# A change to a kernel

A Trainium2 kernel in Tile for eight cores. Each change is traced through the code before it is run; then its result is given, and at the end why.

## The reference

~~~python
import numpy as np
import jax
import jax.numpy as jnp
def _softmax(x, axis=-1):
    return jax.nn.softmax(x, axis=axis)
def _gelu(x):
    return jax.nn.gelu(x, approximate=True)
def _silu(x):
    return jax.nn.silu(x)
def _sigmoid(x):
    return jax.nn.sigmoid(x)
def _layernorm(x, axis=-1, eps=1e-5):
    m = jnp.mean(x, axis=axis, keepdims=True)
    v = jnp.var(x, axis=axis, keepdims=True)
    return (x - m) / jnp.sqrt(v + eps)
def _scatter_add(tgt, idx, src, axis=0):
    return tgt.at[idx].add(src)
def _segment_sum(src, seg, n):
    return jax.ops.segment_sum(src, seg, n)
kernel_name = 'mk_adj_preln_d1_adj_512_981dc4'
def setup_float32(seed: int = 0):
    np.random.seed(seed)
    _w = jnp.asarray
    def _rec_inputs():
        import jax
        import jax.numpy as jnp
        _gk = jax.random.key(0)
        x = 7.22e-05 + 1 * jax.random.normal(jax.random.fold_in(_gk, 1), (16, 1024, 512), jnp.float32)
        _a = jax.random.bernoulli(jax.random.fold_in(_gk, 2), 0.00390625, (16, 1024, 1024))
        _a = jnp.logical_or(_a, jnp.swapaxes(_a, -1, -2))
        _a = jnp.logical_or(_a, jnp.eye(1024, dtype=bool))
        _af = _a.astype(jnp.float32)
        _af = _af * jax.random.uniform(jax.random.fold_in(_gk, 3), (16, 1024, 1024), jnp.float32, 0.05, 1)
        adj = _af
        return x, adj
    x, adj = _rec_inputs()
    def _L0_gnn_setup():
        import jax, jax.numpy as jnp
        import numpy as np
        B, N, D = (8, 2048, 512)
        key = jax.random.key(0)
        ks = jax.random.split(key, 8)
        scale = 0.5 / np.sqrt(D)
        x = jax.random.normal(ks[0], (B, N, D), dtype=jnp.float32)
        adj = jax.random.uniform(ks[1], (B, N, N), dtype=jnp.float32)
        Wq_w = jax.random.normal(ks[2], (D, D), dtype=jnp.float32) * scale
        Wk_w = jax.random.normal(ks[3], (D, D), dtype=jnp.float32) * scale
        Wv_w = jax.random.normal(ks[4], (D, D), dtype=jnp.float32) * scale
        Wq_b = jnp.zeros((D,), dtype=jnp.float32)
        Wk_b = jnp.zeros((D,), dtype=jnp.float32)
        Wv_b = jnp.zeros((D,), dtype=jnp.float32)
        return {'x': x, 'adj': adj, 'Wq_w': Wq_w, 'Wq_b': Wq_b, 'Wk_w': Wk_w, 'Wk_b': Wk_b, 'Wv_w': Wv_w, 'Wv_b': Wv_b}
    _L0_gnn_all = _L0_gnn_setup()
    _L0_gnn_in = {k: v for k, v in _L0_gnn_all.items() if k in ('Wq_w', 'Wq_b', 'Wk_w', 'Wk_b', 'Wv_w', 'Wv_b', )}
    del _L0_gnn_all
    return {
        "x": x,
        "adj": adj,
        "L0_gnn_Wq_w": _L0_gnn_in["Wq_w"],
        "L0_gnn_Wq_b": _L0_gnn_in["Wq_b"],
        "L0_gnn_Wk_w": _L0_gnn_in["Wk_w"],
        "L0_gnn_Wk_b": _L0_gnn_in["Wk_b"],
        "L0_gnn_Wv_w": _L0_gnn_in["Wv_w"],
        "L0_gnn_Wv_b": _L0_gnn_in["Wv_b"],
    }
def reference_float32(x, adj, L0_gnn_Wq_w, L0_gnn_Wq_b, L0_gnn_Wk_w, L0_gnn_Wk_b, L0_gnn_Wv_w, L0_gnn_Wv_b):
    import jax
    import jax.numpy as jnp
    def _L0_gnn_ref(x, adj, Wq_w, Wq_b, Wk_w, Wk_b, Wv_w, Wv_b):
        import jax, jax.numpy as jnp
        import numpy as np
        B, N, D = (8, 2048, 512)
        query = jnp.einsum('bnd,od->bno', x, Wq_w) + Wq_b
        keyt = jnp.einsum('bnd,od->bno', x, Wk_w) + Wk_b
        value = jnp.einsum('bnd,od->bno', x, Wv_w) + Wv_b
        weight = jnp.einsum('bqd,bkd->bqk', query, keyt)
        weight = adj * jnp.exp(weight)
        weight = weight / jnp.sum(weight, axis=2, keepdims=True)
        return jnp.einsum('bqk,bkd->bqd', weight, value)
    h = jnp.maximum(_layernorm(x, axis=-1), 0.0)
    x = x + _L0_gnn_ref(h, adj, L0_gnn_Wq_w, L0_gnn_Wq_b, L0_gnn_Wk_w, L0_gnn_Wk_b, L0_gnn_Wv_w, L0_gnn_Wv_b)
    return x
_drawn_inputs = setup_float32
def setup_float32(seed=0):
    import zlib
    import numpy as np
    out = dict(_drawn_inputs(seed))
    spreads = {'L0_gnn_Wq_b': (0.0, 0.1), 'L0_gnn_Wk_b': (0.0, 0.1), 'L0_gnn_Wv_b': (0.0, 0.1)}
    factors = {}
    for name, (base, spread) in spreads.items():
        noise = np.random.default_rng([zlib.crc32(name.encode()), seed]).standard_normal(out[name].shape)
        drawn = base * np.exp(spread * noise) if base else spread * noise
        out[name] = jnp.asarray(drawn.astype(out[name].dtype))
    for name, factor in factors.items():
        out[name] = (out[name] * factor).astype(out[name].dtype)
    return out
def setup_inputs():
    return {k: jnp.asarray(v).astype(jnp.bfloat16) for k, v in setup_float32(0).items()}
def reference(**inputs):
    out = reference_float32(**{k: v.astype(jnp.float32) for k, v in inputs.items()})
    return jax.tree.map(lambda v: v.astype(jnp.bfloat16), out)
~~~

## The kernel

This version passes the check below.

~~~python
from concourse import mybir, bass
from concourse.libnrt import ArmIdentity
from concourse.kernels.custom_comms.operand import get_peer_info
from concourse.masks import make_identity
BF = mybir.dt.bfloat16
F32 = mybir.dt.float32
ALU = mybir.AluOpType
AF = mybir.ActivationFunctionType
ET = mybir.EngineType
N, D, EPS = 1024, 512, 1e-5
P = "L0_gnn_"
ALL = [list(range(8))]
def input_shard_spec():
    s = ("core_a", "core_b", "hbm")
    return {"x": (s, None, None), "adj": (s, None, None), P + "Wv_w": (s, None)}
def kernel(tc, ins, outs):
    nc = tc.nc
    x, adj, out = ins["x"], ins["adj"], outs[0]
    ov = out.rearrange("(r b) (t p) d -> r b t p d", r=8, p=128)
    pa = {}
    for k in range(128):
        a = ArmIdentity(k, n=128)
        pa[a.logical] = a.pa
    with (
        tc.tile_pool(name="const", bufs=1) as const,
        tc.tile_pool(name="recvp", bufs=1) as recvp,
        tc.tile_pool(name="work", bufs=2) as work,
        tc.tile_pool(name="small", bufs=4) as small,
        tc.tile_pool(name="psmm", bufs=4, space=bass.MemoryType.PSUM) as psmm,
        tc.tile_pool(name="psu", bufs=2, space=bass.MemoryType.PSUM) as psu,
        tc.tile_pool(name="psr", bufs=2, space=bass.MemoryType.PSUM) as psr,
    ):
        hrT = const.tile([128, 4, 4, 2, 4, 32], BF, name="hrT")
        warm = hrT[:].rearrange("p e c u a s -> p (e c u a s)")[:, 0:512]
        nc.vector.memset(warm, 0.0)
        ident = const.tile([128, 128], BF, name="ident")
        make_identity(nc, ident[:])
        epst = const.tile([128, 1], F32, name="epst")
        nc.vector.memset(epst[:], EPS)
        mhalf = const.tile([128, 8], F32, name="mhalf")
        nc.vector.memset(mhalf[:], -0.5)
        wq = const.tile([128, 4, D], BF, name="wq")
        wk = const.tile([128, 4, D], BF, name="wk")
        wv = const.tile([64, D], BF, name="wv")
        wvm = const.tile([128, 4, 64], BF, name="wvm")
        bq = const.tile([128, 4], BF, name="bq")
        bv = const.tile([128, D], BF, name="bv")
        x0p = [const.tile([128, 2, D], BF, name=f"x0p{g}") for g in range(4)]
        x1 = const.tile([128, 8, D], BF, name="x1")
        a4 = [[const.tile([128, 16, 256], BF, name=f"a4_{b}_{h}") for h in range(2)] for b in range(2)]
        recv = [recvp.tile([128, 7, D], BF, name=f"recv{k}") for k in range(8)]
        PAIRS = ((0, 1), (2, 3), (4, 5), (6, 7))
        def xt(b, t):
            if b == 1:
                return x1[:, t, :]
            g = next(g for g in range(4) if t in PAIRS[g])
            return x0p[g][:, PAIRS[g].index(t), :]
        xv = x.rearrange("b (t p) d -> b p t d", p=128)
        def load_x0(g):
            t = PAIRS[g][0]
            nc.sync.dma_start(x0p[g][:], xv[0, :, t:t + 2, :])
        def load_a(b, h):
            for q in range(4):
                src = adj[b, h * 512:(h + 1) * 512, q * 256:(q + 1) * 256].rearrange("(p r) c -> r p c", r=32)
                nc.sync.dma_start(a4[b][h][q * 32:(q + 1) * 32], src)
        wqv = ins[P + "Wq_w"].rearrange("(c p) d -> p c d", p=128)
        wkv = ins[P + "Wk_w"].rearrange("(c p) d -> p c d", p=128)
        load_x0(0)
        for c in range(4):
            if c == 1:
                load_x0(1)
            nc.sync.dma_start(wq[:, c, :], wqv[:, c, :])
            nc.sync.dma_start(wk[:, c, :], wkv[:, c, :])
            if c == 1:
                nc.sync.dma_start(bq[:], ins[P + "Wq_b"].rearrange("(c p) -> p c", p=128))
        nc.sync.dma_start(wv[:], ins[P + "Wv_w"][:, :])
        load_x0(2)
        load_x0(3)
        load_a(0, 0)
        nc.sync.dma_start(bv[:], ins[P + "Wv_b"][None, :].to_broadcast([128, D]))
        nc.sync.dma_start(x1[:], xv[1])
        load_a(0, 1)
        load_a(1, 0)
        load_a(1, 1)
        m = const.tile([128, 4, D], BF, name="m")
        wvt = const.tile([128, 8, 256], BF, name="wvt")
        cb = const.tile([128, 4], F32, name="cb")
        mv0 = [const.tile([128, 2, 2], F32, name=f"mv0_{g}") for g in range(4)]
        rs0 = [const.tile([128, 2], F32, name=f"rs0_{g}") for g in range(4)]
        mv1 = const.tile([128, 8, 2], F32, name="mv1")
        rs1 = const.tile([128, 8], F32, name="rs1")
        nb1 = const.tile([128, 8], F32, name="nb1")
        hT = [const.tile([128, 4, N], BF, name=f"hT{b}") for b in range(2)]
        bgd = []
        def fill(n):
            for _ in range(n):
                if bgd:
                    bgd.pop(0)()
        def dummies(n):
            ps = psu.tile([128, 512], F32, name="u")
            for _ in range(n):
                nc.tensor.matmul(ps[:], warm[:, 0:128], warm, start=True, stop=True)
        def bn0(st, g, k):
            nc.vector.bn_stats(st[:, k, :], x0p[g][:, k, :])
        def agg0(st, g):
            for k in range(2):
                nc.vector.bn_aggr(mv0[g][:, k, :], st[:, k, :])
        def sqrt0(g):
            nc.scalar.activation(rs0[g][:], mv0[g][:, :, 1], AF.Sqrt, bias=epst[:])
        def stats0(g):
            st = small.tile([128, 2, 6], F32, name="st")
            for k in range(2):
                bn0(st, g, k)
            agg0(st, g)
            sqrt0(g)
        def norm0(g):
            nc.vector.reciprocal(rs0[g][:], rs0[g][:])
            res = []
            for k in range(2):
                hn = small.tile([128, D], BF, name="hn")
                nc.vector.tensor_scalar(hn[:], x0p[g][:, k, :], mv0[g][:, k, 0:1], rs0[g][:, k:k + 1], ALU.subtract, ALU.mult)
                res.append(hn)
            return res
        def transpose_h(T, hn, dve=False, pool=None):
            hv = hT[0][:].rearrange("p c (t q s) -> p c t q s", t=8, q=4)
            ps = pool.tile([128, 4, 128], BF, name="mm" if pool is psmm else "rsum") if pool else psu.tile([128, 4, 128], BF, name="u")
            for c in range(4):
                nc.tensor.transpose(ps[:, c, :], hn[:, c * 128:(c + 1) * 128], ident[:])
            t0 = (T % 2) * 4
            dst = hv[:, :, t0:t0 + 4, T // 2, :]
            src = ps[:].rearrange("p c (t s) -> p c t s", t=4)
            if dve:
                nc.vector.tensor_scalar(dst, src, 0.0, None, ALU.max)
            else:
                nc.scalar.activation(dst, src, AF.Relu)
        def make_m(pss, ocs):
            for oc in ocs:
                for dc in range(4):
                    nc.tensor.matmul(pss[dc][:], wq[:, oc, dc * 128:(dc + 1) * 128], wk[:, oc, :], start=oc == 0, stop=oc == 3)
        def make_cb():
            ps = psr.tile([128, 4], F32, name="rsum")
            for ec in range(4):
                for oc in range(4):
                    nc.tensor.matmul(ps[:, ec:ec + 1], wk[:, oc, ec * 128:(ec + 1) * 128], bq[:, oc:oc + 1], start=oc == 0, stop=oc == 3)
            nc.scalar.copy(cb[:], ps[:])
        def make_wvt():
            ps = psu.tile([128, 4, 64], BF, name="u")
            for dc in range(4):
                nc.tensor.transpose(ps[:, dc, :], wv[:, dc * 128:(dc + 1) * 128], ident[0:64, 0:64])
            return ps
        def gather_wvt(ps):
            nc.vector.tensor_copy(wvm[:], ps[:])
            with tc.collective(replica_groups=ALL, shared_outs=[wvt[:]], sems=1, alternate_barrier_sems=True) as cc:
                cc.remote_dma_broadcast_einops(wvt[:], wvm[:].rearrange("p c o -> p (c o)"), remote_sem=cc.sems[0], repeat="R p f -> S p R f")
                cc.wait_inc(cc.sems[0], 16, acquire=[wvt[:]])
        def g_mm(b, ps, ec, i0, n):
            hv = hT[b][:].rearrange("p c (t q s) -> p c q t s", t=8, q=4)
            o = i0 % 512
            for dc in range(4):
                nc.tensor.matmul(ps[:, o:o + n], m[:, dc, ec * 128:(ec + 1) * 128], hv[:, dc, i0 // 256:(i0 + n) // 256],
                                 start=dc == 0, stop=dc == 3)
        def g_out(gT, ps, ec, ib):
            nc.scalar.activation(gT[:, ec, ib * 512:(ib + 1) * 512], ps[:], AF.Identity, bias=cb[:, ec:ec + 1])
        def make_g(b, gT, ib, nf=0, ecs=range(4)):
            for ec in ecs:
                ps = psmm.tile([128, 512], F32, name="mm")
                g_mm(b, ps, ec, ib * 512, 512)
                g_out(gT, ps, ec, ib)
                fill(nf)
        def make_v(b, v, ts, nf=0):
            for t in ts:
                ps = psmm.tile([128, D], F32, name="mm")
                for dc in range(4):
                    nc.tensor.matmul(ps[:], hT[b][:, dc, t * 128:(t + 1) * 128], wvt[:].rearrange("p r (c o) -> p c r o", c=4)[:, dc], start=dc == 0, stop=dc == 3)
                nc.scalar.copy(v[:, t, :].rearrange("p (h c) -> p h c", h=2)[:, :, 0:256], ps[:].rearrange("p (h c) -> p h c", h=2))
                fill(nf)
        def transpose_a(b, q):
            at = work.tile([128, 8, 256], BF, name="at", bufs=3)
            def one(t):
                src = a4[b][q // 2][:, (q % 2) * 8:(q % 2) * 8 + 8, t * 32:(t + 2) * 32].rearrange("p a (t s) -> p t a s", t=2)
                nc.vector.transpose(at[:, t:t + 2, :].rearrange("p t (a r) -> p t a r", r=32), src)
            for t in range(0, 8, 2):
                bgd.append(lambda t=t: one(t))
            return at
        def scores(b, gT, at, i0, n, nf=1, k=None):
            w = work.tile([128, 8, n], BF, name="w", bufs=3)
            k = k or 512 // n
            o = i0 % 256
            for t0 in range(0, 8, k):
                ps = psmm.tile([128, k, n], F32, name="mm")
                for t in range(k):
                    for dc in range(4):
                        nc.tensor.matmul(ps[:, t, :], hT[b][:, dc, (t0 + t) * 128:(t0 + t + 1) * 128], gT[:, dc, i0:i0 + n],
                                         start=dc == 0, stop=dc == 3)
                e = small.tile([128, k, n], BF, name="e", bufs=3)
                nc.scalar.activation(e[:], ps[:], AF.Exp)
                nc.vector.tensor_tensor(w[:, t0:t0 + k, :], e[:], at[:, t0:t0 + k, o:o + n], ALU.mult)
                fill(nf)
            return w
        ris = {}
        def attend_a(b, w, v, T, k=0, early=False):
            u = psu.tile([128, 257], F32, name="u")
            ri = small.tile([128, 1], F32, name="ri")
            ris[T] = ri
            if early:
                r = psmm.tile([128, 1], F32, name="mm")
            for t in range(8):
                if early and t == 6:
                    for z in range(8):
                        nc.tensor.matmul(r[:], w[:, z, :], v[:, z, 256:257], start=z == 0, stop=z == 7)
                    nc.vector.reciprocal(ri[:], r[:])
                n = 256 if early else 257
                nc.tensor.matmul(u[:, 0:n], w[:, t, k * 128:(k + 1) * 128], v[:, t, 0:n], start=t == 0, stop=t == 7)
            if not early:
                nc.vector.reciprocal(ri[:], u[:, 256:257])
            xo = xt(b, T)[:, 0:256]
            nc.vector.scalar_tensor_tensor(xo, u[:, 0:256], ri[:], xo, ALU.mult, ALU.add)
        def attend_b(b, w, v, T, k=0):
            u = psr.tile([128, 256], F32, name="rsum")
            for t in range(8):
                nc.tensor.matmul(u[:], w[:, t, k * 128:(k + 1) * 128], v[:, t, 258:514], start=t == 0, stop=t == 7)
            xo = xt(b, T)[:, 256:512]
            nc.vector.scalar_tensor_tensor(xo, u[:], ris[T][:], xo, ALU.mult, ALU.add)
        def attend(b, w, v, i0, nf=2):
            for k in range(2):
                attend_a(b, w, v, i0 // 128 + k, k)
                attend_b(b, w, v, i0 // 128 + k, k)
                fill(nf)
        def ln1():
            def st1(t):
                st = small.tile([128, 2, 6], F32, name="st")
                for k in range(2):
                    nc.vector.bn_stats(st[:, k, :], x1[:, t + k, :])
                for k in range(2):
                    nc.vector.bn_aggr(mv1[:, t + k, :], st[:, k, :])
            def rs():
                nc.gpsimd.tensor_scalar_add(rs1[:], mv1[:, :, 1], EPS)
                nc.gpsimd.tensor_tensor(rs1[:], rs1[:], mhalf[:], ALU.pow)
                nc.gpsimd.tensor_tensor(nb1[:], mv1[:, :, 0], rs1[:], ALU.mult)
                nc.gpsimd.tensor_scalar_mul(nb1[:], nb1[:], -1.0)
            for t in range(0, 8, 2):
                bgd.append(lambda t=t: st1(t))
            bgd.append(rs)
        def ln1b():
            held = {}
            def nr(t):
                hr = small.tile([128, D], BF, name="hn")
                nc.scalar.activation(hr[:], x1[:, t, :], AF.Relu, bias=nb1[:, t:t + 1], scale=rs1[:, t:t + 1])
                held[t] = hr
            def tr(t):
                nc.vector.transpose(hrT[:, :, :, t % 2, t // 2, :].rearrange("p e c s -> p c e s"),
                                    held.pop(t)[:].rearrange("p (c e s) -> p c e s", c=4, s=32))
            def step(t):
                if t < 8:
                    nr(t)
                    nc.gpsimd.tensor_tensor(x1[:, t, :], x1[:, t, :], bv[:], ALU.add)
                if t > 0:
                    tr(t - 1)
            for t in range(9):
                bgd.append(lambda t=t: step(t))
            bgd.append(shuffle)
        def shuffle():
            dst = hT[1][:].rearrange("p c (u q z) -> p (c u) q z", u=2, q=4)
            src = hrT[:].rearrange("p e c u a s -> p e (c u) (a s)")
            for q in range(4):
                for e in range(4):
                    nc.sync.dma_start(dst[e * 32:(e + 1) * 32, :, q, :], src[q * 32:(q + 1) * 32, e])
        def exchange(b, pieces):
            with tc.collective(replica_groups=ALL, sems=len(pieces), alternate_barrier_sems=True, shared_outs=[r[:] for r in recv]) as cc:
                for arm in tc.SwitchCoreId([ET.Pool, ET.SP], n=128):
                    rank = arm.logical % 8
                    base = arm.logical - rank
                    if rank == 0:
                        cc.wait_entry_barrier(synchronizes=[recv[0][:]])
                        tot = sum(bin(get_peer_info(pa[base + r], pa[base]).peer_dma_mask).count("1") for r in range(1, 8))
                        lag = {len(pieces) - 2: 2, len(pieces) - 1: 0} if len(pieces) > 8 else {}
                        own = list(pieces)
                        for s, (k, lo, hi) in enumerate(pieces):
                            for _ in range(lag.get(s, 1)):
                                ko, l, h = own.pop(0)
                                nc.sync.dma_start(ov[0, b, ko][:, l:h], xt(b, ko)[:, l:h])
                            cc.wait_inc(cc.sems[s], tot, acquire=[recv[k][:, :, lo:hi]])
                            nc.sync.dma_start(ov[1:8, b, k].rearrange("r p d -> p r d")[:, :, lo:hi], recv[k][:, :, lo:hi])
                    else:
                        to = get_peer_info(arm.pa, pa[base])
                        for s, (k, lo, hi) in enumerate(pieces):
                            cc.remote_dma(recv[k][:, rank - 1, lo:hi], xt(b, k)[:, lo:hi], remote_sem=cc.sems[s], pid=to.peer_pid,
                                          routing_id=to.peer_routing_id, dma_engine_mask=to.peer_dma_mask)
        def new_gv():
            v = work.tile([128, 8, 516], BF, name="v")
            nc.vector.memset(v[:, :, 256:258], 1.0)
            return work.tile([128, 4, N], BF, name="gT", bufs=1), v
        def add_bv0(g):
            for k in range(2):
                nc.gpsimd.tensor_tensor(x0p[g][:, k, :], x0p[g][:, k, :], bv[:], ALU.add)
        with tc.manual_schedule(engines={ET.PE, ET.DVE, ET.Activation, ET.Pool}):
            dums = small.tile([128, 1], F32, name="dums", bufs=1)
            nc.scalar.activation(dums[:], epst[:], AF.Sqrt)
            dummies(7)
            pss = []
            for dc in range(4):
                psm = psmm.tile([128, D], F32, name="mm")
                pss.append(psm)
            make_m(pss, (0, 1, 2))
            stats0(0)
            stats0(1)
            h = norm0(0) + norm0(1)
            transpose_h(0, h[0])
            transpose_h(1, h[1])
            transpose_h(2, h[2], True, psr)
            transpose_h(3, h[3], True, psr)
            make_m(pss, (3,))
            psw = make_wvt()
            st2 = small.tile([128, 2, 6], F32, name="st")
            bn0(st2, 2, 0)
            gather_wvt(psw)
            bn0(st2, 2, 1)
            agg0(st2, 2)
            for dc in range(4):
                nc.scalar.copy(m[:, dc, :], pss[dc][:])
            sqrt0(2)
            st3 = small.tile([128, 2, 6], F32, name="st")
            bn0(st3, 3, 0)
            h = norm0(2)
            bn0(st3, 3, 1)
            agg0(st3, 3)
            g0, v0 = new_gv()
            pg = []
            for ec in range(2):
                psg = psu.tile([128, 512], F32, name="u")
                pg.append(psg)
            hv = hT[0][:].rearrange("p c (t q s) -> p c q t s", t=8, q=4)
            for dc in range(4):
                for ec in range(2):
                    nc.tensor.matmul(pg[ec][:], m[:, dc, ec * 128:(ec + 1) * 128], hv[:, dc, 0:2], start=dc == 0, stop=dc == 3)
            make_cb()
            g_out(g0, pg[0], 0, 0)
            sqrt0(3)
            h += norm0(3)
            transpose_h(4, h[0], False, psmm)
            transpose_h(5, h[1], False, psmm)
            g_out(g0, pg[1], 1, 0)
            make_g(0, g0, 0, 0, (2, 3))
            transpose_h(6, h[2], True, psr)
            transpose_h(7, h[3], True, psr)
            dume = small.tile([128, 1], F32, name="dume", bufs=1)
            nc.scalar.activation(dume[:], epst[:], AF.Exp)
            ln1()
            at0 = transpose_a(0, 0)
            at1 = transpose_a(0, 1)
            pg = []
            for ec in range(2):
                psg = psu.tile([128, 512], F32, name="u")
                pg.append(psg)
                g_mm(0, psg, ec, 512, 256)
            for ec in range(2):
                g_mm(0, pg[ec], ec, 768, 256)
                g_out(g0, pg[ec], ec, 1)
                fill(3)
            make_g(0, g0, 1, 2, (2, 3))
            for g in range(4):
                add_bv0(g)
            make_v(0, v0, range(3), 1)
            ln1b()
            make_v(0, v0, range(3, 8), 1)
            w0 = scores(0, g0, at0, 0, 256, 1)
            w1 = scores(0, g0, at1, 256, 256, 1)
            at2 = transpose_a(0, 2)
            attend(0, w0, v0, 0, 2)
            fill(99)
            at3 = transpose_a(0, 3)
            w2 = scores(0, g0, at2, 512, 256, 0)
            attend(0, w1, v0, 256, 2)
            fill(99)
            w3 = scores(0, g0, at3, 768, 256)
            at0 = transpose_a(1, 0)
            attend(0, w2, v0, 512)
            fill(99)
            g1, v1 = new_gv()
            make_g(1, g1, 0)
            attend(0, w3, v0, 768)
            at1 = transpose_a(1, 1)
            make_g(1, g1, 1, 1)
            exchange(0, [(k, 0, D) for k in range(8)])
            fill(99)
            w = scores(1, g1, at0, 0, 128, 0)
            at2 = transpose_a(1, 2)
            make_v(1, v1, range(8), 1)
            attend_a(1, w, v1, 0)
            for T in range(1, 7):
                wn = scores(1, g1, (at0, at1, at2, at3 if T > 5 else None)[T // 2], T * 128, 128, 0)
                attend_b(1, w, v1, T - 1)
                w = wn
                attend_a(1, w, v1, T)
                if T == 2:
                    at3 = transpose_a(1, 3)
                fill(1)
            attend_b(1, w, v1, 6)
            w = scores(1, g1, at3, 896, 128, 0, k=2)
            attend_a(1, w, v1, 7, early=True)
            attend_b(1, w, v1, 7)
            exchange(1, [(k, 0, D) for k in range(4)] + [(k, lo, lo + 256) for k in (4, 5, 6, 7) for lo in (0, 256)])
~~~

## The check

Each version is built for the chip and then run in the instruction-level simulator with its race detector on. The run must end, and the outputs must be finite and agree with the reference within bounds. A version can fail by a data race, a semaphore race, a deadlock, NaN or inf, wrong values, a read of memory that it has not written, or a refusal by the build. The simulator fills memory that was never written with NaN and refuses most reads of bytes that still belong to an earlier tile. Tile gives a tile its slot at its first write; tiles of one tag take their slots in the order in which the code first writes them, while other ready work may be reordered; a deadlock over slots is found when the kernel is built.

## Change 1, to the kernel above

~~~diff
--- before.py
+++ after.py
@@ -12,7 +12,7 @@
 ALL = [list(range(8))]
 def input_shard_spec():
     s = ("core_a", "core_b", "hbm")
-    return {"x": (s, None, None), "adj": (s, None, None), P + "Wv_w": (s, None)}
+    return {"x": (s, None, None), "adj": (s, None, None), P + "Wk_w": (None, s[:2]), P + "Wq_w": (None, s[2])}
 def kernel(tc, ins, outs):
     nc = tc.nc
     x, adj, out = ins["x"], ins["adj"], outs[0]
@@ -39,52 +39,56 @@
         nc.vector.memset(epst[:], EPS)
         mhalf = const.tile([128, 8], F32, name="mhalf")
         nc.vector.memset(mhalf[:], -0.5)
-        wq = const.tile([128, 4, D], BF, name="wq")
-        wk = const.tile([128, 4, D], BF, name="wk")
-        wv = const.tile([64, D], BF, name="wv")
-        wvm = const.tile([128, 4, 64], BF, name="wvm")
+        wq = const.tile([128, 4, 256], BF, name="wq")
+        wk = const.tile([128, 4, 128], BF, name="wk")
+        wv = const.tile([128, 4, D], BF, name="wv")
+        msl = const.tile([128, 258], BF, name="msl")
         bq = const.tile([128, 4], BF, name="bq")
         bv = const.tile([128, D], BF, name="bv")
         x0p = [const.tile([128, 2, D], BF, name=f"x0p{g}") for g in range(4)]
         x1 = const.tile([128, 8, D], BF, name="x1")
         a4 = [[const.tile([128, 16, 256], BF, name=f"a4_{b}_{h}") for h in range(2)] for b in range(2)]
         recv = [recvp.tile([128, 7, D], BF, name=f"recv{k}") for k in range(8)]
-        PAIRS = ((0, 1), (2, 3), (4, 5), (6, 7))
+        PAIRS = ((0, 2), (4, 6), (1, 3), (5, 7))
         def xt(b, t):
             if b == 1:
                 return x1[:, t, :]
             g = next(g for g in range(4) if t in PAIRS[g])
             return x0p[g][:, PAIRS[g].index(t), :]
         xv = x.rearrange("b (t p) d -> b p t d", p=128)
+        x0v = x.rearrange("b (u w p) d -> b w p u d", w=2, p=128)
         def load_x0(g):
-            t = PAIRS[g][0]
-            nc.sync.dma_start(x0p[g][:], xv[0, :, t:t + 2, :])
-        def load_a(b, h):
+            u = 2 * (g % 2)
+            nc.sync.dma_start(x0p[g][:], x0v[0, g // 2, :, u:u + 2, :])
+        def load_a(b, h, n=1):
             for q in range(4):
                 src = adj[b, h * 512:(h + 1) * 512, q * 256:(q + 1) * 256].rearrange("(p r) c -> r p c", r=32)
-                nc.sync.dma_start(a4[b][h][q * 32:(q + 1) * 32], src)
-        wqv = ins[P + "Wq_w"].rearrange("(c p) d -> p c d", p=128)
-        wkv = ins[P + "Wk_w"].rearrange("(c p) d -> p c d", p=128)
+                for z in range(0, 16, 16 // n):
+                    nc.sync.dma_start(a4[b][h][q * 32:(q + 1) * 32, z:z + 16 // n], src[:, z:z + 16 // n])
+        wqv = ins[P + "Wq_w"].rearrange("(p c) d -> p c d", p=128)
+        wkv = ins[P + "Wk_w"].rearrange("(p c) d -> p c d", p=128)
+        wvv = ins[P + "Wv_w"].rearrange("(c p) d -> p c d", p=128)
         load_x0(0)
+        load_x0(1)
         for c in range(4):
-            if c == 1:
-                load_x0(1)
-            nc.sync.dma_start(wq[:, c, :], wqv[:, c, :])
-            nc.sync.dma_start(wk[:, c, :], wkv[:, c, :])
-            if c == 1:
-                nc.sync.dma_start(bq[:], ins[P + "Wq_b"].rearrange("(c p) -> p c", p=128))
-        nc.sync.dma_start(wv[:], ins[P + "Wv_w"][:, :])
+            nc.sync.dma_start(wv[:, c, :], wvv[:, c, :])
         load_x0(2)
+        nc.sync.dma_start(wk[:], wkv)
+        nc.sync.dma_start(bq[:], ins[P + "Wq_b"].rearrange("(p c) -> p c", p=128))
+        nc.sync.dma_start(wq[:], wqv)
         load_x0(3)
-        load_a(0, 0)
+        for t in range(0, 8):
+            nc.sync.dma_start(x1[:, t, :], xv[1, :, t, :])
+        load_a(0, 0, 2)
         nc.sync.dma_start(bv[:], ins[P + "Wv_b"][None, :].to_broadcast([128, D]))
-        nc.sync.dma_start(x1[:], xv[1])
         load_a(0, 1)
         load_a(1, 0)
         load_a(1, 1)
-        m = const.tile([128, 4, D], BF, name="m")
-        wvt = const.tile([128, 8, 256], BF, name="wvt")
+        mg = const.tile([128, 8, 258], BF, name="mg")
+        wvt = const.tile([128, 4, D], BF, name="wvt")
         cb = const.tile([128, 4], F32, name="cb")
+        nm = const.tile([128, 1], F32, name="nm")
+        ssq = const.tile([128, 1], F32, name="ssq")
         mv0 = [const.tile([128, 2, 2], F32, name=f"mv0_{g}") for g in range(4)]
         rs0 = [const.tile([128, 2], F32, name=f"rs0_{g}") for g in range(4)]
         mv1 = const.tile([128, 8, 2], F32, name="mv1")
@@ -107,12 +111,12 @@
                 nc.vector.bn_aggr(mv0[g][:, k, :], st[:, k, :])
         def sqrt0(g):
             nc.scalar.activation(rs0[g][:], mv0[g][:, :, 1], AF.Sqrt, bias=epst[:])
-        def stats0(g):
-            st = small.tile([128, 2, 6], F32, name="st")
-            for k in range(2):
-                bn0(st, g, k)
-            agg0(st, g)
-            sqrt0(g)
+        def stats_act(g, k):
+            junk = small.tile([128, D], BF, name="junk", bufs=1)
+            nc.scalar.activation(junk[:], x0p[g][:, k, :], AF.Copy, scale=-1.0 / D, accum_out=nm[:])
+            yield
+            nc.scalar.activation(junk[:], x0p[g][:, k, :], AF.Square, bias=nm[:], accum_out=ssq[:])
+            yield
         def norm0(g):
             nc.vector.reciprocal(rs0[g][:], rs0[g][:])
             res = []
@@ -133,31 +137,32 @@
                 nc.vector.tensor_scalar(dst, src, 0.0, None, ALU.max)
             else:
                 nc.scalar.activation(dst, src, AF.Relu)
-        def make_m(pss, ocs):
-            for oc in ocs:
-                for dc in range(4):
-                    nc.tensor.matmul(pss[dc][:], wq[:, oc, dc * 128:(dc + 1) * 128], wk[:, oc, :], start=oc == 0, stop=oc == 3)
-        def make_cb():
-            ps = psr.tile([128, 4], F32, name="rsum")
-            for ec in range(4):
+        def make_wvt(c):
+            ps = psmm.tile([128, 4, 128], BF, name="mm")
+            for dc in range(4):
+                nc.tensor.transpose(ps[:, dc, :], wv[:, c, dc * 128:(dc + 1) * 128], ident[:])
+            return ps
+        def make_m():
+            ps = psu.tile([128, 2, 128], F32, name="u")
+            for dc in range(2):
                 for oc in range(4):
-                    nc.tensor.matmul(ps[:, ec:ec + 1], wk[:, oc, ec * 128:(ec + 1) * 128], bq[:, oc:oc + 1], start=oc == 0, stop=oc == 3)
-            nc.scalar.copy(cb[:], ps[:])
-        def make_wvt():
-            ps = psu.tile([128, 4, 64], BF, name="u")
-            for dc in range(4):
-                nc.tensor.transpose(ps[:, dc, :], wv[:, dc * 128:(dc + 1) * 128], ident[0:64, 0:64])
-            return ps
-        def gather_wvt(ps):
-            nc.vector.tensor_copy(wvm[:], ps[:])
-            with tc.collective(replica_groups=ALL, shared_outs=[wvt[:]], sems=1, alternate_barrier_sems=True) as cc:
-                cc.remote_dma_broadcast_einops(wvt[:], wvm[:].rearrange("p c o -> p (c o)"), remote_sem=cc.sems[0], repeat="R p f -> S p R f")
-                cc.wait_inc(cc.sems[0], 16, acquire=[wvt[:]])
+                    nc.tensor.matmul(ps[:, dc, :], wq[:, oc, dc * 128:(dc + 1) * 128], wk[:, oc, :], start=oc == 0, stop=oc == 3)
+            pc = psr.tile([128, 1], F32, name="rsum")
+            for oc in range(4):
+                nc.tensor.matmul(pc[:], wk[:, oc, :], bq[:, oc:oc + 1], start=oc == 0, stop=oc == 3)
+            nc.vector.tensor_copy(msl[:, 256:258].bitcast(F32), pc[:])
+            nc.vector.tensor_copy(msl[:, 0:256], ps[:].rearrange("p c e -> p (c e)"))
+        def gather_m():
+            with tc.collective(replica_groups=ALL, shared_outs=[mg[:]], sems=1, alternate_barrier_sems=True) as cc:
+                cc.remote_dma_broadcast_einops(mg[:], msl[:], remote_sem=cc.sems[0], repeat="R p f -> S p R f")
+                cc.wait_inc(cc.sems[0], 16, acquire=[mg[:]])
+        def get_cb():
+            nc.scalar.copy(cb[:, :, None], mg[:].rearrange("p (c a) f -> p a c f", a=2)[:, 0, :, 256:258].bitcast(F32))
         def g_mm(b, ps, ec, i0, n):
             hv = hT[b][:].rearrange("p c (t q s) -> p c q t s", t=8, q=4)
             o = i0 % 512
             for dc in range(4):
-                nc.tensor.matmul(ps[:, o:o + n], m[:, dc, ec * 128:(ec + 1) * 128], hv[:, dc, i0 // 256:(i0 + n) // 256],
+                nc.tensor.matmul(ps[:, o:o + n], mg[:, 2 * ec + dc // 2, (dc % 2) * 128:(dc % 2) * 128 + 128], hv[:, dc, i0 // 256:(i0 + n) // 256],
                                  start=dc == 0, stop=dc == 3)
         def g_out(gT, ps, ec, ib):
             nc.scalar.activation(gT[:, ec, ib * 512:(ib + 1) * 512], ps[:], AF.Identity, bias=cb[:, ec:ec + 1])
@@ -171,7 +176,7 @@
             for t in ts:
                 ps = psmm.tile([128, D], F32, name="mm")
                 for dc in range(4):
-                    nc.tensor.matmul(ps[:], hT[b][:, dc, t * 128:(t + 1) * 128], wvt[:].rearrange("p r (c o) -> p c r o", c=4)[:, dc], start=dc == 0, stop=dc == 3)
+                    nc.tensor.matmul(ps[:], hT[b][:, dc, t * 128:(t + 1) * 128], wvt[:, dc, :], start=dc == 0, stop=dc == 3)
                 nc.scalar.copy(v[:, t, :].rearrange("p (h c) -> p h c", h=2)[:, :, 0:256], ps[:].rearrange("p (h c) -> p h c", h=2))
                 fill(nf)
         def transpose_a(b, q):
@@ -297,72 +302,71 @@
             dums = small.tile([128, 1], F32, name="dums", bufs=1)
             nc.scalar.activation(dums[:], epst[:], AF.Sqrt)
             dummies(7)
-            pss = []
-            for dc in range(4):
-                psm = psmm.tile([128, D], F32, name="mm")
-                pss.append(psm)
-            make_m(pss, (0, 1, 2))
-            stats0(0)
-            stats0(1)
-            h = norm0(0) + norm0(1)
+            st0 = small.tile([128, 2, 6], F32, name="st")
+            bn0(st0, 0, 0)
+            bn0(st0, 0, 1)
+            agg0(st0, 0)
+            sa = stats_act(1, 1)
+            next(sa)
+            st1 = small.tile([128, 2, 6], F32, name="st")
+            bn0(st1, 1, 0)
+            nc.vector.bn_aggr(mv0[1][:, 0, :], st1[:, 0, :])
+            sqrt0(0)
+            next(sa)
+            nc.scalar.activation(rs0[1][:, 0:1], mv0[1][:, 0, 1:2], AF.Sqrt, bias=epst[:])
+            nc.scalar.activation(rs0[1][:, 1:2], ssq[:], AF.Sqrt, bias=epst[:], scale=1.0 / D)
+            h = norm0(0)
+            nc.vector.reciprocal(rs0[1][:], rs0[1][:])
+            for k in range(2):
+                hn = small.tile([128, D], BF, name="hn")
+                h.append(hn)
+            nc.vector.tensor_scalar(h[2][:], x0p[1][:, 0, :], mv0[1][:, 0, 0:1], rs0[1][:, 0:1], ALU.subtract, ALU.mult)
+            nc.vector.tensor_scalar(h[3][:], x0p[1][:, 1, :], nm[:], rs0[1][:, 1:2], ALU.add, ALU.mult)
+            for c in range(4):
+                psw = make_wvt(c)
+                if c == 3:
+                    nc.vector.tensor_copy(wvt[:, :, c * 128:(c + 1) * 128], psw[:])
+                else:
+                    nc.scalar.copy(wvt[:, :, c * 128:(c + 1) * 128], psw[:])
             transpose_h(0, h[0])
-            transpose_h(1, h[1])
-            transpose_h(2, h[2], True, psr)
-            transpose_h(3, h[3], True, psr)
-            make_m(pss, (3,))
-            psw = make_wvt()
+            transpose_h(2, h[1])
+            transpose_h(4, h[2], True, psr)
+            transpose_h(6, h[3], True, psr)
             st2 = small.tile([128, 2, 6], F32, name="st")
             bn0(st2, 2, 0)
-            gather_wvt(psw)
             bn0(st2, 2, 1)
             agg0(st2, 2)
-            for dc in range(4):
-                nc.scalar.copy(m[:, dc, :], pss[dc][:])
+            g0, v0 = new_gv()
+            make_v(0, v0, range(1))
             sqrt0(2)
+            make_m()
+            gather_m()
+            h = norm0(2)
             st3 = small.tile([128, 2, 6], F32, name="st")
             bn0(st3, 3, 0)
-            h = norm0(2)
             bn0(st3, 3, 1)
             agg0(st3, 3)
-            g0, v0 = new_gv()
-            pg = []
-            for ec in range(2):
-                psg = psu.tile([128, 512], F32, name="u")
-                pg.append(psg)
-            hv = hT[0][:].rearrange("p c (t q s) -> p c q t s", t=8, q=4)
-            for dc in range(4):
-                for ec in range(2):
-                    nc.tensor.matmul(pg[ec][:], m[:, dc, ec * 128:(ec + 1) * 128], hv[:, dc, 0:2], start=dc == 0, stop=dc == 3)
-            make_cb()
-            g_out(g0, pg[0], 0, 0)
+            make_v(0, v0, range(1, 2))
             sqrt0(3)
             h += norm0(3)
-            transpose_h(4, h[0], False, psmm)
-            transpose_h(5, h[1], False, psmm)
-            g_out(g0, pg[1], 1, 0)
-            make_g(0, g0, 0, 0, (2, 3))
-            transpose_h(6, h[2], True, psr)
+            make_v(0, v0, range(2, 3))
+            transpose_h(1, h[0], True)
+            transpose_h(3, h[1], True)
+            make_v(0, v0, range(3, 4))
+            transpose_h(5, h[2], True, psr)
             transpose_h(7, h[3], True, psr)
             dume = small.tile([128, 1], F32, name="dume", bufs=1)
             nc.scalar.activation(dume[:], epst[:], AF.Exp)
             ln1()
             at0 = transpose_a(0, 0)
+            make_v(0, v0, range(4, 8), 1)
             at1 = transpose_a(0, 1)
-            pg = []
-            for ec in range(2):
-                psg = psu.tile([128, 512], F32, name="u")
-                pg.append(psg)
-                g_mm(0, psg, ec, 512, 256)
-            for ec in range(2):
-                g_mm(0, pg[ec], ec, 768, 256)
-                g_out(g0, pg[ec], ec, 1)
-                fill(3)
-            make_g(0, g0, 1, 2, (2, 3))
+            get_cb()
+            make_g(0, g0, 0, 2)
             for g in range(4):
                 add_bv0(g)
-            make_v(0, v0, range(3), 1)
             ln1b()
-            make_v(0, v0, range(3, 8), 1)
+            make_g(0, g0, 1, 2)
             w0 = scores(0, g0, at0, 0, 256, 1)
             w1 = scores(0, g0, at1, 256, 256, 1)
             at2 = transpose_a(0, 2)
~~~

### Trace

1. The diff, hunk by hunk.
 - Spec: `Wv_w` is whole on each core. `Wk_w` is split by columns over `s[:2]` (4 × 128) and `Wq_w` over `s[2]` (2 × 256).
 - Tiles: `wq` [128,4,256], `wk` [128,4,128], `wv` [128,4,512], `msl` [128,258], `mg` [128,8,258], `wvt` [128,4,512], `nm`, `ssq`. `wvm` and `m` go.
 - Loads: new `PAIRS`, `load_x0`, `load_a(…, n)`, `(p c)` weight views, `x1` in eight DMAs.
 - Helpers: `stats_act`, per-column `make_wvt`, `make_m`, `gather_m`, `get_cb`; `g_mm` reads `mg`, `make_v` reads `wvt[:, dc, :]`.
 - Schedule: the head through the first half of batch 0 is rewritten, using tags mm, u, rsum, st, hn, junk.

2. Do the x tiles reach the names that read them? In `"b (u w p) d -> b w p u d"` the row tile is t = 2u + w. g=0: w=0, u=0,1, tiles 0,2. g=1: tiles 4,6. g=2: w=1, tiles 1,3. g=3: tiles 5,7. `PAIRS = ((0, 2), (4, 6), (1, 3), (5, 7))` agrees, and `xt` looks up through it, so the residual and `exchange` follow.

3. `load_a`: `src` is [32,16,256]. With n=2, z is 0 and 8, and `z:z + 8` indexes both sides' second dim. With n=1 the one trip covers 0:16. All 16 are written.

4. `make_v(0, v0, range(1))` now precedes the odd tiles. Does it read unwritten columns of `hT[0]`? `transpose_h` writes `hv[:, :, t0:t0 + 4, T // 2, :]` with `t0 = (T % 2) * 4`. T=0,2,4,6 write t=0..3 for q=0..3, which is columns 0:512. `make_v` tiles 0..3 read exactly these. Tiles 4..7 come after T=1,3,5,7, as does every `g_mm`. The list `h` holds tiles 0,2,4,6 at first, then 1,3,5,7, and the `transpose_h` calls name them so.

5. Statistics of tile 6. The `Copy` with `scale=-1.0 / D` and `accum_out=nm[:]` gives −mean. `Square` with `bias=nm[:]` sums (x − mean)² into `ssq`. Sqrt with scale 1/D and bias eps gives the deviation, `reciprocal(rs0[1][:])` inverts both columns, and `ALU.add` of `nm` then `ALU.mult` normalises. Both columns of `rs0[1]` are written before the reciprocal. The Trainium skill (ScalarE activation tables) states that the accumulator adds the fp32 results along the free dim; `nm` and `ssq` are F32 and the bf16 `junk` is unread. Two F32 pointer scalars share a dtype. `mv0[1][:, 1, :]` stays unwritten, and no printed line reads it, since `sqrt0(1)` and `norm0(1)` are no longer called.

6. Weights. `make_wvt(c)` puts Wv[c·128+o, dc·128+d] at ps[d, dc, o]; the copy lands in `wvt[:, :, c * 128:(c + 1) * 128]`. `wvt[:, dc, :]` is then 128 × 512, the right moving operand. All four c are copied, three by ScalarE and one by VectorE, before the first `make_v`.

7. M. `wq`, `wk` and `bq` all use o = 4p + c, so the four `oc` trips cover each o once. Out is [d, e] per dc. The two groups share one bank, but dc=0 finishes before dc=1 issues `start`; the Trainium skill (PSUM) says that a first matmul clears bits and not data, so dc=0's sum stays. `pc` is in a psr bank of its own.

8. Does the gather order match? By the tuple order core_a, core_b, hbm, the same as that of x, rank r has column block r // 2 of Wk and half r % 2 of Wq. `g_mm` reads `mg[:, 2 * ec + dc // 2, (dc % 2) * 128 …]`: ec=1, dc=3 gives rank 3, block 1, half 1, second 128. Correct. `get_cb` takes a=0, hence ranks 0,2,4,6 for c=0..3: block c.

9. The bitcast. Columns 256:258 of `msl` start at byte 512, and rank rows of `mg` step 516 bytes; both are multiples of 4. The strided view [128,4,2] becomes [128,4,1], matching `cb[:, :, None]`. All 258 columns of `msl` are written before the send. Seen as bf16, the low half of an fp32 bias may have a NaN pattern. Does a computation read it as bf16? `g_mm` stops at column 256, and `get_cb` reads F32. Only the remote copy carries these bytes, with bf16 on both sides, so they are moved unchanged. Whether a finite check looks at a DMA's payload is not shown; this stays a risk.

10. PSUM slots. psu (2 slots): dummies, T0, T2, `make_m`, T1, T3. `make_m` waits for T0's ScalarE Relu, T1 for T2's, T3 for the VectorE copy of `ps` to `msl`; each stands earlier in its engine's order. psr: T4, T6, `pc`, T5, T7; each release is an earlier VectorE operation. psmm: four `make_wvt` tiles, then `make_v` 0 takes the slot that the c=0 ScalarE copy frees. No wait points forward.

11. SBUF slots. hn (4): the first four are freed by transposes T0, T2, T4, T6 on TensorE, which precede `norm0(2)` and `norm0(3)` in code order. Space: removed 17,920 bytes per partition; added 2048 + 1024 + 4096 + 544 + 4128 + 4096 + 64 + 1024 = 17,024. It shrinks.

12. Engine order across the gather. `gather_m` needs `msl`, whose VectorE copies need `make_m`; nothing on that path needs another core's result. Its semaphore wait is met by each rank's send. ScalarE stops at `get_cb` and TensorE at `make_g`, both after all work that any core's send needs. No cycle; the semaphore count keeps 16.

13. Background list. After `ln1` and `at0`: 4 st1, rs, 4. `make_v(…, range(4, 8), 1)` pops the four st1. `at1` brings the list to 9; `make_g` with nf=2 pops 8: rs, `at0`'s 4, three of `at1`'s. `ln1b` brings it to 11; the second `make_g` pops 8: the last of `at1`, then steps 0..6. `scores` w0 pops step 7, step 8 and `shuffle`. `at0` is whole before w0, `at1` before w1, and `hT[1]` before `make_g(1, …)`. `nb1` and `rs1` precede step 0.

14. `add_bv0` writes x0p on GpSimd after every normalising read in code order, and Tile orders such a write after earlier reads. `sqrt0(3)` still precedes the Exp preload.

15. Weighing. No definite fault was found. The riskiest new access is the F32 bias carried inside the bf16 `mg`, closed by `256:258].bitcast(F32)` on both ends and by `cc.wait_inc(cc.sems[0], 16, acquire=[mg[:]])`. What remains is a finite check on those payload bytes, and the builder's view of the partial-axis spec. A pass is forecast.

Verdict before the run: it passes the check (chance of passing: 70 in 100).

### Result

The version produced NaN or inf.

~~~text
concourse.bass_interp.WorkerFailure: Worker process crashed during simulation: 6 (exit code 1)
Worker 6 raised bass_rust.NonfiniteError: msl_129 has 1 nan elements, 0.0030281007751937986%
~~~

## Trying a fix

Step 9 of the trace found this fault and left it as a risk. `msl_129` is worker 6's `msl`; one NaN among its 128 × 258 = 33,024 bf16 elements is the 0.0030281% of the message. While the send reads `msl[:]` as BF, columns 256:258 must hold two finite bf16 values.

~~~diff
--- before.py
+++ after.py
@@ -151,5 +151,6 @@
             for oc in range(4):
                 nc.tensor.matmul(pc[:], wk[:, oc, :], bq[:, oc:oc + 1], start=oc == 0, stop=oc == 3)
-            nc.vector.tensor_copy(msl[:, 256:258].bitcast(F32), pc[:])
+            nc.vector.tensor_copy(msl[:, 256:257], pc[:])
+            nc.vector.tensor_tensor(msl[:, 257:258], pc[:], msl[:, 256:257], ALU.subtract)
             nc.vector.tensor_copy(msl[:, 0:256], ps[:].rearrange("p c e -> p (c e)"))
         def gather_m():
@@ -158,5 +159,6 @@
                 cc.wait_inc(cc.sems[0], 16, acquire=[mg[:]])
         def get_cb():
-            nc.scalar.copy(cb[:, :, None], mg[:].rearrange("p (c a) f -> p a c f", a=2)[:, 0, :, 256:258].bitcast(F32))
+            mgv = mg[:].rearrange("p (c a) f -> p a c f", a=2)
+            nc.vector.tensor_tensor(cb[:, :, None], mgv[:, 0, :, 256:257], mgv[:, 0, :, 257:258], ALU.add)
         def g_mm(b, ps, ec, i0, n):
             hv = hT[b][:].rearrange("p c (t q s) -> p c q t s", t=8, q=4)
~~~

Column 256 carries the bias rounded to bf16 and column 257 the rest of it, so every sent element is a finite number and their fp32 sum restores the bias closely. Sizes and the count of 16 stay. VectorE now waits for the gather at `get_cb`, but its work for the send stands earlier, so no cycle arises. The remaining risk is a later fault that the NaN stop hid, such as the gather order or a race. Chance of passing: 80 in 100.

The patched version passed the check.

The run confirms that the patched version finishes with finite outputs within the bounds; it was not run on a chip. It does not test the two edits singly or measure the split's rounding. The patch removes the NaN patterns that the check refuses and keeps the gather; it mends no fault that a chip would meet. It gives up the exact fp32 bias and moves the `cb` step from ScalarE to VectorE, whose later work then waits for the gather. No other printed send carries fp32 bits as bf16.

## Why change 1 failed

The rule that decides the case is that the check tests what an instruction or a DMA reads in the dtype of the view through which it is read, here BF, since the send takes `msl[:]` with no bitcast. It comes from the message's percentage, which counts the BF elements of `msl`; an F32 view would have half as many. The message names the tile and not the instruction, so the reader is likely `remote_dma_broadcast_einops(mg[:], msl[:], …)`, which takes all 258 columns as BF.

The lower-addressed column of the bias pair held the fp32's low 16 bits. As bf16 they are NaN when the eight exponent positions are all ones and the fraction is nonzero, about 1 value in 256. The upper half of a finite fp32 is never a bf16 NaN.

Before the change each core computed its whole bias and kept it in F32 by `nc.scalar.copy(cb[:], ps[:])`; its gather sent only genuine bf16 weights, in `wvm`.

The failing code moves the bytes with BF on both ends and reads them back only as F32. The Trainium skill (DMA) lists a cast only where the dtypes differ, float32r apart. On a chip the same bits would arrive and be read as the intended fp32 bias, so only the checker objects.

The trace in hindsight. Step 9 found the exact spot: the low half "may have a NaN pattern". It then asked whether "a computation read it as bf16" and rested on "they are moved unchanged", which answers for the chip and not for the check; the finite check it named only as "a risk". Step 15 kept the payload test as a leftover risk beside a forecast of a pass at 70. Its claim that the access is "closed" by the bitcasts on both ends is the false step: the send between those ends takes the same bytes as BF.

The printed code allowed more. `msl` is declared BF, the send names `msl[:]` whole, and the check demands no NaN. With 128 biases per core and a rate near 1 in 256, about half a NaN per core is expected. Over four distinct `Wk_w` column blocks (the two halves of `Wq_w` share a block's bias), that is about two, so a hit was likelier than not. That estimate was never made.

Deciding steps that hold are 8, the gather order, and 12, the engine order across the gather, which the patched version still relies on. Step 11's 17,920 against 17,024 bytes and step 13's pops also hold on recount.

To carry over. When a change packs fp32 values through `bitcast` into a bf16 tile that is then sent or read whole as bf16, count how often the low half is a bf16 NaN pattern, and treat the finite check as seeing each read in the dtype of its view, which is the tile's declared dtype only where the read takes no bitcast.
